# A change to a kernel

A Trainium2 kernel in Tile for eight cores. Each change is traced through the code before it is run; then its result is given, and at the end why.

## The inputs

From the reference program:

~~~python
kernel_name = 'mk_xattn_ffn_d1_seqx_r8_48dec6'
~~~

The reference program's inputs, by name, type and shape, before any split over the cores:

~~~text
x: bfloat16 [64, 64, 128]
ctx_1024: bfloat16 [64, 64, 128]
L0_xattn_Wq: bfloat16 [128, 128]
L0_xattn_bq: bfloat16 [128]
L0_xattn_Wk: bfloat16 [128, 128]
L0_xattn_bk: bfloat16 [128]
L0_xattn_Wv: bfloat16 [128, 128]
L0_xattn_bv: bfloat16 [128]
L0_xattn_Wo: bfloat16 [128, 128]
L0_xattn_bo: bfloat16 [128]
L0_ffn_gate_w: bfloat16 [8, 128]
L0_ffn_w1: bfloat16 [8, 128, 448]
L0_ffn_w2: bfloat16 [8, 448, 128]
L0_ffn_w3: bfloat16 [8, 128, 448]
~~~

## The kernel

This version passes the check below.

~~~python
import ml_dtypes
import numpy as np
import concourse.bass as bass
import concourse.tile as tile
from concourse import mybir
from concourse.libnrt import (
    PhysicalAddress,
    get_dma_mask_from_physical,
    logical_to_physical_core_id,
)
BF = mybir.dt.bfloat16
F32 = mybir.dt.float32
ALU = mybir.AluOpType
ACTF = mybir.ActivationFunctionType
AX = mybir.AxisListType
ENG = mybir.EngineType
NP = 4
EPS = 1e-5
CAP = 20
SCALE = float(1.0 / np.sqrt(8.0))
def input_shard_spec():
    eight = ("core_a", "core_b", "hbm")
    return {"x": (eight, None, None), "ctx_1024": (eight, None, None)}
def _constants():
    i = np.arange(128)
    ident = np.eye(128, dtype=np.float32)
    tri = ((i[:, None] // 64 == i[None, :] // 64) & (i[:, None] <= i[None, :])).astype(np.float32)
    kmask = np.repeat((i[:, None] // 8) % 8 == np.arange(8)[None, :], 64, axis=1).astype(np.float32)
    slot = np.arange(40)
    mine = slot[None, :] // CAP == i[:, None] // 64
    code = np.where(mine, slot[None, :] % CAP + 1, -1).astype(np.float32)
    codes = np.repeat(code[:, :, None], 8, axis=2).reshape(128, 320)
    first = np.concatenate([ident, -ident], axis=1).astype(ml_dtypes.bfloat16)
    third = np.concatenate([tri, codes], axis=1).astype(ml_dtypes.bfloat16)
    return first, kmask.astype(ml_dtypes.bfloat16), third
def kernel(tc, ins, outs):
    nc = tc.nc
    out = outs[0]
    V, S, G, T = nc.vector, nc.scalar, nc.gpsimd, nc.tensor
    first, second, third = _constants()
    c1_dram = nc.inline_tensor(first, name="consts_a")
    c2_dram = nc.inline_tensor(second, name="consts_b")
    c3_dram = nc.inline_tensor(third, name="consts_c")
    with (
        tc.sbuf_pool(name="keep", bufs=1) as keep,
        tc.sbuf_pool(name="work", bufs=2) as work,
        tc.psum_pool(name="psa", bufs=4) as psa,
        tc.psum_pool(name="psm", bufs=2) as psm,
        tc.psum_pool(name="psf", bufs=2) as psf,
    ):
        def bankA(shape, dt=F32):
            return psa.tile(shape, dt, tag="bankA", name="bankA")
        def bankM(shape, dt=F32):
            return psm.tile(shape, dt, tag="bankM", name="bankM")
        def bankF(shape, dt=F32):
            return psf.tile(shape, dt, tag="bankF", name="bankF")
        x_sb = keep.tile([128, NP, 128], BF, name="x_sb")
        c_sb = keep.tile([128, 2, 2, 128], BF, name="c_sb")
        c1 = keep.tile([128, 256], BF, name="c1")
        c2 = keep.tile([128, 512], BF, name="c2")
        c3 = keep.tile([128, 128 + 320], BF, name="c3")
        w_sb = keep.tile([128, 4, 128], BF, name="w_sb")
        bias = keep.tile([128, 3], BF, name="bias")
        bo = keep.tile([1, 128], BF, name="bo")
        gw = keep.tile([8, 128], BF, name="gw")
        w1 = keep.tile([128, 8, 512], BF, name="w1")
        w3 = keep.tile([128, 8, 512], BF, name="w3")
        w2 = keep.tile([128, 8, 4, 128], BF, name="w2")
        def tok(ap):
            return ap.rearrange("b s d -> (b s) d").rearrange("(p t) d -> t p d", t=128)
        def pairs(ap):
            return ap.rearrange("b s d -> (b s) d").rearrange("(h m y) d -> m h y d", m=128, y=2)
        xv, cv = tok(ins["x"]), pairs(ins["ctx_1024"])
        nc.sync.dma_start(out=c1[:], in_=c1_dram[:, :])
        nc.scalar.dma_start(out=c_sb[:], in_=cv)
        nc.sync.dma_start(out=x_sb[:, 0:2], in_=xv[:, 0:2])
        nc.scalar.dma_start(out=w_sb[:, 1, :], in_=ins["L0_xattn_Wk"][:, :])
        nc.sync.dma_start(out=bias[:, 1:2], in_=ins["L0_xattn_bk"][:].unsqueeze(1))
        nc.scalar.dma_start(out=w_sb[:, 0, :], in_=ins["L0_xattn_Wq"][:, :])
        nc.sync.dma_start(out=bias[:, 0:1], in_=ins["L0_xattn_bq"][:].unsqueeze(1))
        nc.sync.dma_start(out=c2[:], in_=c2_dram[:, :])
        nc.sync.dma_start(out=x_sb[:, 2:4], in_=xv[:, 2:4])
        nc.sync.dma_start(out=w_sb[:, 2, :], in_=ins["L0_xattn_Wv"][:, :])
        nc.sync.dma_start(out=w_sb[:, 3, :], in_=ins["L0_xattn_Wo"][:, :])
        nc.sync.dma_start(out=c3[:], in_=c3_dram[:, :])
        nc.gpsimd.dma_start(out=bias[:, 2:3], in_=ins["L0_xattn_bv"][:].unsqueeze(1))
        nc.gpsimd.dma_start(out=bo[:], in_=ins["L0_xattn_bo"][:].unsqueeze(0))
        nc.gpsimd.dma_start(out=gw[:], in_=ins["L0_ffn_gate_w"][:, :])
        for h in range(2):
            e = slice(4 * h, 4 * h + 4)
            nc.sync.dma_start(out=w1[:, e, 0:448], in_=ins["L0_ffn_w1"][e].rearrange("e d f -> d e f"))
            nc.sync.dma_start(out=w3[:, e, 0:448], in_=ins["L0_ffn_w3"][e].rearrange("e d f -> d e f"))
            for q in range(4):
                nc.sync.dma_start(
                    out=w2[:, 4 * h + q, 0:3],
                    in_=ins["L0_ffn_w2"][4 * h + q, 0:384].rearrange("(c p) d -> p c d", p=128),
                )
            nc.sync.dma_start(
                out=w2[0:64, e, 3], in_=ins["L0_ffn_w2"][e, 384:448].rearrange("e p d -> p e d")
            )
        S.preload_act_table_set("natural_log_exp_and_others")
        ident = c1[:, 0:128]
        nident = c1[:, 128:256]
        kmask = c2[:].rearrange("p (j k) -> p j k", j=8)
        tri = c3[:, 0:128]
        codes = c3[:, 128:448].rearrange("p (c e) -> p c e", e=8)
        warm = keep.tile([128, 512], BF, name="warm")
        eps = keep.tile([128, 1], F32, name="eps")
        vbd = keep.tile([128, 8, 8, 2, 9], BF, name="vbd")
        ones = keep.tile([1, 128], BF, name="ones")
        comb = keep.tile([128, NP, 8, 64], BF, name="comb")
        gbuf = [keep.tile([128, 4, 2, 64], BF, name=f"gbuf{k}") for k in range(3)]
        wT = keep.tile([128, 4, 128], BF, name="wT")
        cT = keep.tile([128, NP, 128], BF, name="cT")
        kT = keep.tile([128, NP, 128], BF, name="kT")
        kx = keep.tile([128, 8, 8, 64], BF, name="kx")
        qT = keep.tile([128, NP, 128], BF, name="qT")
        xT = keep.tile([128, NP, 128], BF, name="xT")
        xn = keep.tile([128, NP, 128], BF, name="xn")
        cb = keep.tile([1, 128], BF, name="cb")
        gT = keep.tile([128, 8], BF, name="gT")
        wqT, wkT, wvT, woT = (wT[:, n, :] for n in range(4))
        st1 = keep.tile([128, NP, 6], F32, name="st1")
        mv1 = keep.tile([128, NP, 2], F32, name="mv1")
        rs1 = keep.tile([128, NP], F32, name="rs1")
        x1 = keep.tile([128, NP, 128], BF, name="x1")
        xn2 = keep.tile([128, NP, 128], BF, name="xn2")
        lg = keep.tile([128, NP, 8], F32, name="lg")
        top = keep.tile([128, NP, 8], F32, name="top")
        sel = keep.tile([128, NP, 8], BF, name="sel")
        posk = keep.tile([128, NP, 8], BF, name="posk")
        disp = keep.tile([128, NP, 40, 8], BF, name="disp")
        xd = keep.tile([128, 2, 8, 2, 40], BF, name="xd")
        dl = keep.tile([128, NP, 8], F32, name="dl")
        ex = keep.tile([128, NP, 8], F32, name="ex")
        sm = keep.tile([128, NP], F32, name="sm")
        rsm = keep.tile([128, NP], F32, name="rsm")
        pr = keep.tile([128, NP, 8], BF, name="pr")
        cbT = keep.tile([128, 2, 8, 128], BF, name="cbT")
        ob = keep.tile([128, NP, 128], BF, name="ob")
        gath = keep.tile([128, 2, 8, 2, 128], BF, name="gath")
        def fills():
            V.memset(warm[:], 0.0)
            V.memset(eps[:], EPS)
            V.memset(vbd[:], 0.0)
            for j2 in range(2):
                V.memset(vbd[64 * j2 : 64 * j2 + 64, :, :, j2, 8:9], 1.0)
            V.memset(ones[:], 1.0)
            G.memset(w1[:, :, 448:512], 0.0)
            G.memset(w3[:, :, 448:512], 0.0)
            G.memset(w2[64:128, :, 3], 0.0)
            for g in gbuf:
                G.memset(g[:], 0.0)
            G.memset(comb[:], 0.0)
        def keep_warm(n):
            pz = bankM([128, 512])
            for k in range(n):
                T.matmul(pz[:], warm[:, 0:128], warm[:])
        def load_w(n):
            pw = bankM([128, 128], BF)
            T.transpose(pw[:], w_sb[:, n, :], ident)
            S.copy(wT[:, n], pw[:])
        def load_ctx(h):
            pc = bankF([128, 2, 128], BF)
            for y in range(2):
                T.transpose(pc[:, y, :], c_sb[:, h, y, :], ident)
            V.tensor_copy(
                cT[:, 2 * h : 2 * h + 2].rearrange("d p (b y i) -> d (p b) y i", b=2, y=2),
                pc[:].rearrange("d y (b i) -> d b y i", b=4),
            )
        def keys(p0, p1):
            n = p1 - p0
            pk = bankA([128, n, 128])
            T.matmul(pk[:].rearrange("d p t -> d (p t)"), wkT, cT[:, p0:p1].rearrange("d p t -> d (p t)"))
            S.activation(kT[:, p0:p1], pk[:], ACTF.Identity, bias=bias[:, 1:2])
        def mask_keys(eng, p):
            return eng.tensor_tensor(
                kx[:, 2 * p : 2 * p + 2],
                kT[:, p].rearrange("d (b k) -> d b k", b=2).unsqueeze(2).broadcast_to([128, 2, 8, 64]),
                kmask.unsqueeze(1).broadcast_to([128, 2, 8, 64]),
                ALU.mult,
            )
        def stats1(p0, p1):
            for p in range(p0, p1):
                V.bn_stats(st1[:, p], x_sb[:, p, :])
                V.bn_aggr(mv1[:, p], st1[:, p])
            S.activation(rs1[:, p0:p1], mv1[:, p0:p1, 1], ACTF.Ln, bias=eps[:])
            S.activation(rs1[:, p0:p1], rs1[:, p0:p1], ACTF.Exp, scale=-0.5)
        def norm1(p):
            V.tensor_scalar(
                xn[:, p, :], x_sb[:, p, :], mv1[:, p, 0:1], rs1[:, p : p + 1], ALU.subtract, ALU.mult
            )
        def queries(p0, p1):
            n = p1 - p0
            px = bankF([128, n, 128], BF)
            for p in range(p0, p1):
                T.transpose(px[:, p - p0, :], xn[:, p, :], ident)
            S.copy(xT[:, p0:p1], px[:])
            pq = bankA([128, n, 128])
            T.matmul(pq[:].rearrange("d p t -> d (p t)"), wqT, xT[:, p0:p1].rearrange("d p t -> d (p t)"))
            S.activation(qT[:, p0:p1], pq[:], ACTF.Identity, bias=bias[:, 0:1])
        def values():
            pv = bankA([128, 8, 8, 8])
            for b in range(8):
                cols = cT[:].rearrange("d p t -> d (p t)")[:, 64 * b : 64 * b + 64]
                for j2 in range(2):
                    T.matmul(
                        pv[64 * j2 : 64 * j2 + 64, b],
                        cols,
                        wvT.rearrange("d (h j e) -> d h j e", j=2, e=8)[:, :, j2],
                    )
            for j2 in range(2):
                r = slice(64 * j2, 64 * j2 + 64)
                S.copy(vbd[r, :, :, j2, 0:8], pv[r])
        def out_bias():
            pcb = bankM([1, 128])
            T.matmul(pcb[:], bias[:, 2:3], woT)
            V.tensor_tensor(cb[:], pcb[:], bo[:], ALU.add)
            pg = bankM([128, 8], BF)
            T.transpose(pg[:], gw[:], ident[0:8, 0:8])
            V.tensor_copy(gT[:], pg[:])
        A = [dict() for p in range(NP)]
        def scores(p):
            a = A[p]
            a["sc"] = [bankA([128, 8, 64]) for r in range(2)]
            for b2 in range(2):
                for r in range(2):
                    rows = slice(64 * r, 64 * r + 64)
                    T.matmul(
                        a["sc"][r][64 * b2 : 64 * b2 + 64],
                        qT[rows, p, 64 * b2 : 64 * b2 + 64],
                        kx[rows, 2 * p + b2].rearrange("d j k -> d (j k)"),
                    )
            a["mx"] = work.tile([128, 2, 8], BF, name="mx", tag="mx")
            a["pT"] = work.tile([128, 2, 4, 2, 64], BF, name="pT", tag="pT")
        def maxes(p, r):
            V.tensor_reduce(A[p]["mx"][:, r], A[p]["sc"][r][:], AX.X, ALU.max)
        def scores_t(p):
            a = A[p]
            a["st"] = [bankA([128, 4, 2, 64]) for r in range(2)]
            for jp in range(4):
                for b2 in range(2):
                    for r in range(2):
                        rows = slice(64 * r, 64 * r + 64)
                        T.matmul(
                            a["st"][r][:, jp, b2],
                            kx[rows, 2 * p + b2, 2 * jp : 2 * jp + 2].rearrange("d j k -> d (j k)"),
                            qT[rows, p, 64 * b2 : 64 * b2 + 64],
                            start=jp == 0 and b2 == 0,
                            stop=False,
                        )
        def expo(p, r):
            a = A[p]
            for jp in range(4):
                for j2 in range(2):
                    h = 2 * jp + j2
                    T.matmul(
                        a["st"][r][64 * j2 : 64 * j2 + 64, jp],
                        a["mx"][:, r, h : h + 1].broadcast_to([128, 64]),
                        nident,
                        start=False,
                        stop=jp == 3,
                    )
            S.activation(a["pT"][:, r], a["st"][r][:], ACTF.Exp, scale=SCALE)
        def av(p, r):
            a = A[p]
            if r == 0:
                a["po"] = bankM([128, 8, 2, 9])
            for jp in range(4):
                for b2 in range(2):
                    T.matmul(
                        a["po"][64 * b2 : 64 * b2 + 64, 4 * r + jp],
                        a["pT"][:, r, jp, b2],
                        vbd[:, 2 * p + b2, 4 * r + jp].rearrange("k j d -> k (j d)"),
                    )
        def norm(p):
            a = A[p]
            rec = work.tile([128, 8, 2], F32, name="rec", tag="rec")
            V.reciprocal(rec[:], a["po"][:, :, :, 8])
            a["on"] = work.tile([128, 8, 2, 8], BF, name="on", tag="on")
            V.tensor_tensor(
                a["on"][:],
                a["po"][:, :, :, 0:8],
                rec[:].unsqueeze(3).broadcast_to([128, 8, 2, 8]),
                ALU.mult,
            )
        def turn_o(p):
            a = A[p]
            pot = bankM([128, 128], BF)
            T.transpose(pot[:], a["on"][:].rearrange("q h j d -> q (h j d)"), ident)
            a["oT"] = work.tile([128, 128], BF, name="oT", tag="oT")
            S.copy(a["oT"][:], pot[:])
        def project(p):
            a = A[p]
            a["py"] = bankF([128, 128])
            T.matmul(a["py"][:], ident, x_sb[:, p, :], start=True, stop=False)
            T.matmul(a["py"][:], ones[:], cb[:], start=False, stop=False)
            T.matmul(a["py"][:], a["oT"][:], woT, start=False, stop=True)
        def stats2(p):
            a = A[p]
            st2 = work.tile([128, 6], F32, name="ln_st", tag="ln_st")
            a["mv"] = work.tile([128, 2], F32, name="ln_mv", tag="ln_mv")
            V.bn_stats(st2[:], a["py"][:])
            V.bn_aggr(a["mv"][:], st2[:])
        def rstd2(p):
            a = A[p]
            a["rs"] = work.tile([128, 1], F32, name="ln_rs", tag="ln_rs")
            S.activation(a["rs"][:], a["mv"][:, 1:2], ACTF.Ln, bias=eps[:])
            S.activation(a["rs"][:], a["rs"][:], ACTF.Exp, scale=-0.5)
            S.copy(x1[:, p, :], a["py"][:])
        def norm2(p):
            a = A[p]
            nb = work.tile([128, 1], F32, name="ln_nb", tag="ln_nb")
            V.scalar_tensor_tensor(nb[:], a["mv"][:, 0:1], -1.0, a["rs"][:], ALU.mult, ALU.mult)
            S.activation(xn2[:, p, :], a["py"][:], ACTF.Identity, bias=nb[:], scale=a["rs"][:])
        def turn_x(p):
            a = A[p]
            pxt = bankF([128, 128], BF)
            T.transpose(pxt[:], xn2[:, p, :], ident)
            a["x2T"] = work.tile([128, 128], BF, name="x2T", tag="x2T")
            S.copy(a["x2T"][:], pxt[:])
        def logits(p):
            plg = bankF([128, 8])
            T.matmul(plg[:], A[p]["x2T"][:], gT[:])
            V.tensor_copy(lg[:, p], plg[:])
            V.max(top[:, p, :], lg[:, p, :])
        sh = [128, 2, 8]
        def select(h):
            hp = slice(2 * h, 2 * h + 2)
            V.tensor_tensor(sel[:, hp], lg[:, hp], top[:, hp, 1:2].broadcast_to(sh), ALU.is_ge)
            V.tensor_tensor(dl[:, hp], lg[:, hp], top[:, hp, 0:1].broadcast_to(sh), ALU.subtract)
            S.activation(ex[:, hp], dl[:, hp], ACTF.Exp)
            ppos = bankM([128, 2, 8])
            T.matmul(ppos[:], tri, sel[:, hp])
            V.tensor_tensor(posk[:, hp], ppos[:], sel[:, hp], ALU.mult)
        def dispatch(p):
            V.tensor_tensor(
                disp[:, p],
                posk[:, p].unsqueeze(1).broadcast_to([128, 40, 8]),
                codes,
                ALU.is_equal,
            )
            pd = bankA([128, 40, 8])
            T.matmul(pd[:], xn2[:, p, :], disp[:, p])
            S.copy(xd[:, p // 2, :, p % 2, :], pd[:].rearrange("d c e -> d e c"))
        def probs(h):
            hp = slice(2 * h, 2 * h + 2)
            V.tensor_reduce(sm[:, hp], ex[:, hp], AX.X, ALU.add)
            V.reciprocal(rsm[:, hp], sm[:, hp])
            V.tensor_tensor(pr[:, hp], ex[:, hp], rsm[:, hp].unsqueeze(2).broadcast_to(sh), ALU.mult)
            for p in (2 * h, 2 * h + 1):
                G.tensor_tensor(
                    comb[:, p, :, 0:40],
                    disp[:, p].rearrange("t c e -> t e c"),
                    pr[:, p].unsqueeze(2).broadcast_to([128, 8, 40]),
                    ALU.mult,
                )
        def combine_weights(h):
            pct = bankM([128, 8, 128], BF)
            for p2 in range(2):
                for e in range(8):
                    T.transpose(pct[64 * p2 : 64 * p2 + 64, e, :], comb[:, 2 * h + p2, e, :], ident)
            V.tensor_copy(cbT[:, h], pct[:])
        X = [dict() for k in range(16)]
        PF = [None, None]
        def residual(h):
            PF[h] = [bankF([128, 128]) for p2 in range(2)]
            for p2 in range(2):
                T.matmul(PF[h][p2][:], ident, x1[:, 2 * h + p2, :], start=True, stop=False)
        def hidden(k):
            h, e = divmod(k, 8)
            a = X[k]
            a["h1"] = bankA([128, 4, 80])
            a["h3"] = bankA([128, 4, 80])
            rhs = xd[:, h, e].rearrange("d p c -> d (p c)")
            for c in range(4):
                T.matmul(a["h1"][:, c, :], w1[:, e, 128 * c : 128 * c + 128], rhs)
            for c in range(4):
                T.matmul(a["h3"][:, c, :], w3[:, e, 128 * c : 128 * c + 128], rhs)
        def gate(k):
            a = X[k]
            sl = work.tile([128, 4, 80], BF, name="sl", tag="sl")
            S.activation(sl[:], a["h1"][:], ACTF.Silu)
            a["g"] = gbuf[k % 3]
            V.tensor_tensor(
                a["g"][:, :, :, 0:40],
                a["h3"][:].rearrange("f k (p c) -> f k p c", p=2),
                sl[:].rearrange("f k (p c) -> f k p c", p=2),
                ALU.mult,
            )
        def down(k):
            a, e = X[k], k % 8
            pe = bankM([128, 128])
            for c in range(4):
                T.matmul(
                    pe[:], a["g"][:, c].rearrange("f p c -> f (p c)"), w2[:, e, c, :],
                    start=c == 0, stop=c == 3,
                )
            a["eo"] = work.tile([128, 128], BF, name="eo", tag="eo")
            S.copy(a["eo"][:], pe[:])
        def combine(k):
            h, e = divmod(k, 8)
            for p2 in range(2):
                r = slice(64 * p2, 64 * p2 + 64)
                T.matmul(PF[h][p2][:], cbT[r, h, e, :], X[k]["eo"][r, :], start=False, stop=e == 7)
        def finish(h):
            S.copy(ob[:, 2 * h, :], PF[h][0][:])
            V.tensor_copy(ob[:, 2 * h + 1, :], PF[h][1][:])
        rows = out.rearrange("b s d -> (b s) d").rearrange("(r h p t) d -> t h r p d", r=8, h=2, t=128)
        def gather(cc, h):
            arr = cc.sems[h]
            hp = slice(2 * h, 2 * h + 2)
            for arm in tc.SwitchCoreId([ENG.Pool, ENG.SP], n=256):
                rank = arm.logical % 8
                if rank == 0:
                    nc.sync.dma_start(out=rows[:, h, 0], in_=ob[:, hp])
                    inc = 0
                    for r in range(1, 8):
                        src = logical_to_physical_core_id(
                            arm.logical % 128 + r, arm.node_id_4 & 1, trn_type="TRN2"
                        )
                        inc += get_dma_mask_from_physical(src, arm.pa.phys).bit_count()
                    if h == 0:
                        cc.wait_entry_barrier(synchronizes=[gath[:]])
                    cc.wait_inc(arr, inc, acquire=[gath[:, h]])
                    for p in range(2):
                        nc.sync.dma_start(out=rows[:, h, 1:8, p], in_=gath[:, h, 1:8, p])
                else:
                    root = logical_to_physical_core_id(
                        arm.logical % 128 - rank, arm.node_id_4 & 1, trn_type="TRN2"
                    )
                    to = PhysicalAddress.from_phys(root, node_id=arm.node_id_4)
                    cc.remote_dma(
                        gath[:, h, rank], ob[:, hp], remote_sem=arr, pid=to.pnc, routing_id=to.rid,
                        dma_engine_mask=get_dma_mask_from_physical(arm.pa.phys, root),
                    )
        fills()
        with tc.manual_schedule(engines={ENG.PE, ENG.Activation, ENG.DVE}):
            keep_warm(5)
            load_w(1)
            load_ctx(0)
            load_ctx(1)
            keys(0, 1)
            stats1(0, 1)
            load_w(0)
            keys(1, 2)
            norm1(0)
            queries(0, 1)
            mask_keys(V, 0)
            stats1(1, 2)
            norm1(1)
            scores(0)
            keys(2, 4)
            dve_keys = mask_keys(V, 1)
            queries(1, 2)
            scores_t(0)
            load_w(2)
            for p in (2, 3):
                i = mask_keys(G, p)
                tc.add_manual_dep(
                    i.ins,
                    dve_keys.ins.name,
                    mybir.DependencyInfo(mybir.DependencyClass.Sync, mybir.DependencyReason.DATA),
                    reason="shared port",
                )
            values()
            load_w(3)
            for i in range(NP):
                maxes(i, 0)
                expo(i, 0)
                if i > 0:
                    norm(i - 1)
                    turn_o(i - 1)
                else:
                    stats1(2, 4)
                maxes(i, 1)
                expo(i, 1)
                if i == 0:
                    norm1(2)
                    norm1(3)
                    out_bias()
                if i > 1:
                    norm2(i - 2)
                if i > 0:
                    project(i - 1)
                if i + 1 < NP:
                    scores(i + 1)
                av(i, 0)
                if i == 0:
                    queries(2, 4)
                if i > 0:
                    stats2(i - 1)
                    rstd2(i - 1)
                if i > 1:
                    turn_x(i - 2)
                if i + 1 < NP:
                    scores_t(i + 1)
                av(i, 1)
                if i > 1:
                    logits(i - 2)
            norm(3)
            turn_o(3)
            norm2(2)
            project(3)
            turn_x(2)
            stats2(3)
            rstd2(3)
            logits(2)
            norm2(3)
            select(0)
            turn_x(3)
            dispatch(0)
            dispatch(1)
            logits(3)
            probs(0)
            select(1)
        with tc.collective(replica_groups=[list(range(8))], shared_outs=[gath[:]], sems=2) as cc:
            with tc.manual_schedule(engines={ENG.PE, ENG.Activation, ENG.DVE}):
                residual(0)
                hidden(0)
                dispatch(2)
                dispatch(3)
                hidden(1)
                gate(0)
                probs(1)
                combine_weights(0)
                for k in range(16):
                    if k + 1 < 16:
                        gate(k + 1)
                    down(k)
                    if k + 2 < 16:
                        hidden(k + 2)
                    if k > 0:
                        combine(k - 1)
                    if k == 4:
                        combine_weights(1)
                    if k == 8:
                        finish(0)
                        residual(1)
                combine(15)
                finish(1)
            gather(cc, 0)
            gather(cc, 1)
~~~

## The check

Each version is built for the chip and then run in the instruction-level simulator with its race detector on. The run must end, and the outputs must be finite and agree with the reference within bounds. A version can fail by a data race, a semaphore race, a deadlock, NaN or inf, wrong values, a read of memory that it has not written, or a refusal by the build. The simulator fills memory that was never written with NaN and refuses most reads of bytes that still belong to an earlier tile. Tile gives a tile its slot at its first write; tiles of one tag take their slots in the order in which the code first writes them, while other ready work may be reordered; a deadlock over slots is found when the kernel is built.

## Change 1, to the kernel above

~~~diff
--- before.py
+++ after.py
@@ -25,39 +25,36 @@
     i = np.arange(128)
     ident = np.eye(128, dtype=np.float32)
     tri = ((i[:, None] // 64 == i[None, :] // 64) & (i[:, None] <= i[None, :])).astype(np.float32)
-    kmask = np.repeat((i[:, None] // 8) % 8 == np.arange(8)[None, :], 64, axis=1).astype(np.float32)
+    qmask = ((i[:, None] // 8) % 8 == np.arange(8)[None, :]).astype(np.float32)
     slot = np.arange(40)
     mine = slot[None, :] // CAP == i[:, None] // 64
     code = np.where(mine, slot[None, :] % CAP + 1, -1).astype(np.float32)
     codes = np.repeat(code[:, :, None], 8, axis=2).reshape(128, 320)
-    first = np.concatenate([ident, -ident], axis=1).astype(ml_dtypes.bfloat16)
+    first = np.concatenate([ident, -ident, qmask], axis=1).astype(ml_dtypes.bfloat16)
     third = np.concatenate([tri, codes], axis=1).astype(ml_dtypes.bfloat16)
-    return first, kmask.astype(ml_dtypes.bfloat16), third
+    return first, third
 def kernel(tc, ins, outs):
     nc = tc.nc
     out = outs[0]
     V, S, G, T = nc.vector, nc.scalar, nc.gpsimd, nc.tensor
-    first, second, third = _constants()
+    first, third = _constants()
     c1_dram = nc.inline_tensor(first, name="consts_a")
-    c2_dram = nc.inline_tensor(second, name="consts_b")
-    c3_dram = nc.inline_tensor(third, name="consts_c")
+    c3_dram = nc.inline_tensor(third, name="consts_b")
     with (
         tc.sbuf_pool(name="keep", bufs=1) as keep,
         tc.sbuf_pool(name="work", bufs=2) as work,
-        tc.psum_pool(name="psa", bufs=4) as psa,
-        tc.psum_pool(name="psm", bufs=2) as psm,
-        tc.psum_pool(name="psf", bufs=2) as psf,
+        tc.psum_pool(name="ps", bufs=1) as ps,
     ):
-        def bankA(shape, dt=F32):
-            return psa.tile(shape, dt, tag="bankA", name="bankA")
-        def bankM(shape, dt=F32):
-            return psm.tile(shape, dt, tag="bankM", name="bankM")
-        def bankF(shape, dt=F32):
-            return psf.tile(shape, dt, tag="bankF", name="bankF")
+        turn = {}
+        def bank(kind, shape, dt=F32):
+            ids = {"sc": (0, 1), "st": (2, 3, 4), "m": (5, 6, 7)}.get(kind, (kind,))
+            n = turn.get(kind, 0)
+            turn[kind] = n + 1
+            k = ids[n % len(ids)]
+            return ps.tile(shape, dt, tag=f"bank{k}", name=f"bank{k}")
         x_sb = keep.tile([128, NP, 128], BF, name="x_sb")
         c_sb = keep.tile([128, 2, 2, 128], BF, name="c_sb")
-        c1 = keep.tile([128, 256], BF, name="c1")
-        c2 = keep.tile([128, 512], BF, name="c2")
+        c1 = keep.tile([128, 264], BF, name="c1")
         c3 = keep.tile([128, 128 + 320], BF, name="c3")
         w_sb = keep.tile([128, 4, 128], BF, name="w_sb")
         bias = keep.tile([128, 3], BF, name="bias")
@@ -73,14 +70,14 @@
         xv, cv = tok(ins["x"]), pairs(ins["ctx_1024"])
         nc.sync.dma_start(out=c1[:], in_=c1_dram[:, :])
         nc.scalar.dma_start(out=c_sb[:], in_=cv)
-        nc.sync.dma_start(out=x_sb[:, 0:2], in_=xv[:, 0:2])
-        nc.scalar.dma_start(out=w_sb[:, 1, :], in_=ins["L0_xattn_Wk"][:, :])
+        nc.sync.dma_start(out=w_sb[:, 1, :], in_=ins["L0_xattn_Wk"][:, :])
+        nc.scalar.dma_start(out=x_sb[:, 0:1], in_=xv[:, 0:1])
         nc.sync.dma_start(out=bias[:, 1:2], in_=ins["L0_xattn_bk"][:].unsqueeze(1))
-        nc.scalar.dma_start(out=w_sb[:, 0, :], in_=ins["L0_xattn_Wq"][:, :])
+        nc.sync.dma_start(out=w_sb[:, 0, :], in_=ins["L0_xattn_Wq"][:, :])
         nc.sync.dma_start(out=bias[:, 0:1], in_=ins["L0_xattn_bq"][:].unsqueeze(1))
-        nc.sync.dma_start(out=c2[:], in_=c2_dram[:, :])
+        nc.sync.dma_start(out=x_sb[:, 1:2], in_=xv[:, 1:2])
+        nc.sync.dma_start(out=w_sb[:, 2, :], in_=ins["L0_xattn_Wv"][:, :])
         nc.sync.dma_start(out=x_sb[:, 2:4], in_=xv[:, 2:4])
-        nc.sync.dma_start(out=w_sb[:, 2, :], in_=ins["L0_xattn_Wv"][:, :])
         nc.sync.dma_start(out=w_sb[:, 3, :], in_=ins["L0_xattn_Wo"][:, :])
         nc.sync.dma_start(out=c3[:], in_=c3_dram[:, :])
         nc.gpsimd.dma_start(out=bias[:, 2:3], in_=ins["L0_xattn_bv"][:].unsqueeze(1))
@@ -101,7 +98,7 @@
         S.preload_act_table_set("natural_log_exp_and_others")
         ident = c1[:, 0:128]
         nident = c1[:, 128:256]
-        kmask = c2[:].rearrange("p (j k) -> p j k", j=8)
+        qmask = c1[:, 256:264]
         tri = c3[:, 0:128]
         codes = c3[:, 128:448].rearrange("p (c e) -> p c e", e=8)
         warm = keep.tile([128, 512], BF, name="warm")
@@ -109,7 +106,11 @@
         vbd = keep.tile([128, 8, 8, 2, 9], BF, name="vbd")
         ones = keep.tile([1, 128], BF, name="ones")
         comb = keep.tile([128, NP, 8, 64], BF, name="comb")
-        gbuf = [keep.tile([128, 4, 2, 64], BF, name=f"gbuf{k}") for k in range(3)]
+        gbuf = [keep.tile([128, 2, 2, 64], BF, name=f"gbuf{k}") for k in range(6)]
+        kmask = keep.tile([128, 8, 64], BF, name="kmask")
+        x1f = keep.tile([128, NP, 128], F32, name="x1f")
+        ebase = keep.tile([128, 16], F32, name="ebase")
+        mhalf = keep.tile([128, 1], F32, name="mhalf")
         wT = keep.tile([128, 4, 128], BF, name="wT")
         cT = keep.tile([128, NP, 128], BF, name="cT")
         kT = keep.tile([128, NP, 128], BF, name="kT")
@@ -142,26 +143,28 @@
         def fills():
             V.memset(warm[:], 0.0)
             V.memset(eps[:], EPS)
-            V.memset(vbd[:], 0.0)
+            V.memset(mhalf[:], -0.5)
+            V.memset(ebase[:], float(np.e))
+            V.memset(ones[:], 1.0)
+            G.memset(vbd[:], 0.0)
             for j2 in range(2):
-                V.memset(vbd[64 * j2 : 64 * j2 + 64, :, :, j2, 8:9], 1.0)
-            V.memset(ones[:], 1.0)
+                G.memset(vbd[64 * j2 : 64 * j2 + 64, :, :, j2, 8:9], 1.0)
             G.memset(w1[:, :, 448:512], 0.0)
             G.memset(w3[:, :, 448:512], 0.0)
             G.memset(w2[64:128, :, 3], 0.0)
             for g in gbuf:
                 G.memset(g[:], 0.0)
             G.memset(comb[:], 0.0)
-        def keep_warm(n):
-            pz = bankM([128, 512])
+        def keep_warm(kind, n, cols=512):
+            pz = bank(kind, [128, 512])
             for k in range(n):
-                T.matmul(pz[:], warm[:, 0:128], warm[:])
+                T.matmul(pz[:, 0:cols], warm[:, 0:128], warm[:, 0:cols])
         def load_w(n):
-            pw = bankM([128, 128], BF)
+            pw = bank("m", [128, 128], BF)
             T.transpose(pw[:], w_sb[:, n, :], ident)
             S.copy(wT[:, n], pw[:])
         def load_ctx(h):
-            pc = bankF([128, 2, 128], BF)
+            pc = bank("m", [128, 2, 128], BF)
             for y in range(2):
                 T.transpose(pc[:, y, :], c_sb[:, h, y, :], ident)
             V.tensor_copy(
@@ -170,14 +173,14 @@
             )
         def keys(p0, p1):
             n = p1 - p0
-            pk = bankA([128, n, 128])
+            pk = bank("st", [128, n, 128])
             T.matmul(pk[:].rearrange("d p t -> d (p t)"), wkT, cT[:, p0:p1].rearrange("d p t -> d (p t)"))
             S.activation(kT[:, p0:p1], pk[:], ACTF.Identity, bias=bias[:, 1:2])
         def mask_keys(eng, p):
             return eng.tensor_tensor(
                 kx[:, 2 * p : 2 * p + 2],
                 kT[:, p].rearrange("d (b k) -> d b k", b=2).unsqueeze(2).broadcast_to([128, 2, 8, 64]),
-                kmask.unsqueeze(1).broadcast_to([128, 2, 8, 64]),
+                kmask[:].unsqueeze(1).broadcast_to([128, 2, 8, 64]),
                 ALU.mult,
             )
         def stats1(p0, p1):
@@ -192,15 +195,15 @@
             )
         def queries(p0, p1):
             n = p1 - p0
-            px = bankF([128, n, 128], BF)
+            px = bank("m", [128, n, 128], BF)
             for p in range(p0, p1):
                 T.transpose(px[:, p - p0, :], xn[:, p, :], ident)
             S.copy(xT[:, p0:p1], px[:])
-            pq = bankA([128, n, 128])
+            pq = bank("st", [128, n, 128])
             T.matmul(pq[:].rearrange("d p t -> d (p t)"), wqT, xT[:, p0:p1].rearrange("d p t -> d (p t)"))
             S.activation(qT[:, p0:p1], pq[:], ACTF.Identity, bias=bias[:, 0:1])
         def values():
-            pv = bankA([128, 8, 8, 8])
+            pv = bank("st", [128, 8, 8, 8])
             for b in range(8):
                 cols = cT[:].rearrange("d p t -> d (p t)")[:, 64 * b : 64 * b + 64]
                 for j2 in range(2):
@@ -213,16 +216,16 @@
                 r = slice(64 * j2, 64 * j2 + 64)
                 S.copy(vbd[r, :, :, j2, 0:8], pv[r])
         def out_bias():
-            pcb = bankM([1, 128])
+            pcb = bank("m", [1, 128])
             T.matmul(pcb[:], bias[:, 2:3], woT)
             V.tensor_tensor(cb[:], pcb[:], bo[:], ALU.add)
-            pg = bankM([128, 8], BF)
+            pg = bank("m", [128, 8], BF)
             T.transpose(pg[:], gw[:], ident[0:8, 0:8])
             V.tensor_copy(gT[:], pg[:])
         A = [dict() for p in range(NP)]
         def scores(p):
             a = A[p]
-            a["sc"] = [bankA([128, 8, 64]) for r in range(2)]
+            a["sc"] = [bank("sc", [128, 8, 64]) for r in range(2)]
             for b2 in range(2):
                 for r in range(2):
                     rows = slice(64 * r, 64 * r + 64)
@@ -231,13 +234,13 @@
                         qT[rows, p, 64 * b2 : 64 * b2 + 64],
                         kx[rows, 2 * p + b2].rearrange("d j k -> d (j k)"),
                     )
-            a["mx"] = work.tile([128, 2, 8], BF, name="mx", tag="mx")
-            a["pT"] = work.tile([128, 2, 4, 2, 64], BF, name="pT", tag="pT")
+            a["mx"] = [work.tile([128, 8], BF, name=f"mx{r}", tag=f"mx{r}") for r in range(2)]
+            a["pT"] = [work.tile([128, 4, 2, 64], BF, name=f"pT{r}", tag=f"pT{r}") for r in range(2)]
         def maxes(p, r):
-            V.tensor_reduce(A[p]["mx"][:, r], A[p]["sc"][r][:], AX.X, ALU.max)
+            V.tensor_reduce(A[p]["mx"][r][:], A[p]["sc"][r][:], AX.X, ALU.max)
         def scores_t(p):
             a = A[p]
-            a["st"] = [bankA([128, 4, 2, 64]) for r in range(2)]
+            a["st"] = [bank("st", [128, 4, 2, 64]) for r in range(2)]
             for jp in range(4):
                 for b2 in range(2):
                     for r in range(2):
@@ -249,28 +252,29 @@
                             start=jp == 0 and b2 == 0,
                             stop=False,
                         )
-        def expo(p, r):
+        def less_max(p, r):
             a = A[p]
             for jp in range(4):
                 for j2 in range(2):
                     h = 2 * jp + j2
                     T.matmul(
                         a["st"][r][64 * j2 : 64 * j2 + 64, jp],
-                        a["mx"][:, r, h : h + 1].broadcast_to([128, 64]),
+                        a["mx"][r][:, h : h + 1].broadcast_to([128, 64]),
                         nident,
                         start=False,
                         stop=jp == 3,
                     )
-            S.activation(a["pT"][:, r], a["st"][r][:], ACTF.Exp, scale=SCALE)
+        def expo(p, r):
+            S.activation(A[p]["pT"][r][:], A[p]["st"][r][:], ACTF.Exp, scale=SCALE)
         def av(p, r):
             a = A[p]
             if r == 0:
-                a["po"] = bankM([128, 8, 2, 9])
+                a["po"] = bank("m", [128, 8, 2, 9])
             for jp in range(4):
                 for b2 in range(2):
                     T.matmul(
                         a["po"][64 * b2 : 64 * b2 + 64, 4 * r + jp],
-                        a["pT"][:, r, jp, b2],
+                        a["pT"][r][:, jp, b2],
                         vbd[:, 2 * p + b2, 4 * r + jp].rearrange("k j d -> k (j d)"),
                     )
         def norm(p):
@@ -284,43 +288,48 @@
                 rec[:].unsqueeze(3).broadcast_to([128, 8, 2, 8]),
                 ALU.mult,
             )
-        def turn_o(p):
-            a = A[p]
-            pot = bankM([128, 128], BF)
+        def turn_o(p, copy):
+            a = A[p]
+            pot = bank("m", [128, 128], BF)
             T.transpose(pot[:], a["on"][:].rearrange("q h j d -> q (h j d)"), ident)
             a["oT"] = work.tile([128, 128], BF, name="oT", tag="oT")
-            S.copy(a["oT"][:], pot[:])
-        def project(p):
-            a = A[p]
-            a["py"] = bankF([128, 128])
-            T.matmul(a["py"][:], ident, x_sb[:, p, :], start=True, stop=False)
-            T.matmul(a["py"][:], ones[:], cb[:], start=False, stop=False)
-            T.matmul(a["py"][:], a["oT"][:], woT, start=False, stop=True)
+            copy(a["oT"][:], pot[:])
+        def project(p, copy):
+            py = bank("m", [128, 128])
+            T.matmul(py[:], ident, x_sb[:, p, :], start=True, stop=False)
+            T.matmul(py[:], ones[:], cb[:], start=False, stop=False)
+            T.matmul(py[:], A[p]["oT"][:], woT, start=False, stop=True)
+            copy(x1f[:, p, :], py[:])
+            G.tensor_copy(x1[:, p, :], x1f[:, p, :])
         def stats2(p):
             a = A[p]
             st2 = work.tile([128, 6], F32, name="ln_st", tag="ln_st")
             a["mv"] = work.tile([128, 2], F32, name="ln_mv", tag="ln_mv")
-            V.bn_stats(st2[:], a["py"][:])
+            V.bn_stats(st2[:], x1f[:, p, :])
             V.bn_aggr(a["mv"][:], st2[:])
         def rstd2(p):
             a = A[p]
             a["rs"] = work.tile([128, 1], F32, name="ln_rs", tag="ln_rs")
             S.activation(a["rs"][:], a["mv"][:, 1:2], ACTF.Ln, bias=eps[:])
             S.activation(a["rs"][:], a["rs"][:], ACTF.Exp, scale=-0.5)
-            S.copy(x1[:, p, :], a["py"][:])
+        def rstd2_pool(p):
+            a = A[p]
+            a["rs"] = work.tile([128, 1], F32, name="ln_rs", tag="ln_rs")
+            V.tensor_scalar(a["rs"][:], a["mv"][:, 1:2], EPS, None, ALU.add)
+            G.tensor_tensor(a["rs"][:], a["rs"][:], mhalf[:], ALU.pow)
         def norm2(p):
             a = A[p]
-            nb = work.tile([128, 1], F32, name="ln_nb", tag="ln_nb")
-            V.scalar_tensor_tensor(nb[:], a["mv"][:, 0:1], -1.0, a["rs"][:], ALU.mult, ALU.mult)
-            S.activation(xn2[:, p, :], a["py"][:], ACTF.Identity, bias=nb[:], scale=a["rs"][:])
-        def turn_x(p):
-            a = A[p]
-            pxt = bankF([128, 128], BF)
+            V.tensor_scalar(
+                xn2[:, p, :], x1f[:, p, :], a["mv"][:, 0:1], a["rs"][:], ALU.subtract, ALU.mult
+            )
+        def turn_x(p, copy):
+            a = A[p]
+            pxt = bank("m", [128, 128], BF)
             T.transpose(pxt[:], xn2[:, p, :], ident)
             a["x2T"] = work.tile([128, 128], BF, name="x2T", tag="x2T")
-            S.copy(a["x2T"][:], pxt[:])
+            copy(a["x2T"][:], pxt[:])
         def logits(p):
-            plg = bankF([128, 8])
+            plg = bank("m", [128, 8])
             T.matmul(plg[:], A[p]["x2T"][:], gT[:])
             V.tensor_copy(lg[:, p], plg[:])
             V.max(top[:, p, :], lg[:, p, :])
@@ -328,19 +337,28 @@
         def select(h):
             hp = slice(2 * h, 2 * h + 2)
             V.tensor_tensor(sel[:, hp], lg[:, hp], top[:, hp, 1:2].broadcast_to(sh), ALU.is_ge)
+            ppos = bank("m", [128, 2, 8])
+            T.matmul(ppos[:], tri, sel[:, hp])
             V.tensor_tensor(dl[:, hp], lg[:, hp], top[:, hp, 0:1].broadcast_to(sh), ALU.subtract)
+            V.tensor_tensor(posk[:, hp], ppos[:], sel[:, hp], ALU.mult)
+        def exp_probs(h):
+            hp = slice(2 * h, 2 * h + 2)
             S.activation(ex[:, hp], dl[:, hp], ACTF.Exp)
-            ppos = bankM([128, 2, 8])
-            T.matmul(ppos[:], tri, sel[:, hp])
-            V.tensor_tensor(posk[:, hp], ppos[:], sel[:, hp], ALU.mult)
-        def dispatch(p):
+        def exp_probs_pool(h):
+            hp = slice(2 * h, 2 * h + 2)
+            G.tensor_tensor(
+                ex[:, hp].rearrange("t p e -> t (p e)"), ebase[:],
+                dl[:, hp].rearrange("t p e -> t (p e)"), ALU.pow,
+            )
+        def slots(p):
             V.tensor_tensor(
                 disp[:, p],
                 posk[:, p].unsqueeze(1).broadcast_to([128, 40, 8]),
                 codes,
                 ALU.is_equal,
             )
-            pd = bankA([128, 40, 8])
+        def dispatch(p):
+            pd = bank("m", [128, 40, 8])
             T.matmul(pd[:], xn2[:, p, :], disp[:, p])
             S.copy(xd[:, p // 2, :, p % 2, :], pd[:].rearrange("d c e -> d e c"))
         def probs(h):
@@ -355,8 +373,8 @@
                     pr[:, p].unsqueeze(2).broadcast_to([128, 8, 40]),
                     ALU.mult,
                 )
-        def combine_weights(h):
-            pct = bankM([128, 8, 128], BF)
+        def combine_weights(h, kind):
+            pct = bank(kind, [128, 8, 128], BF)
             for p2 in range(2):
                 for e in range(8):
                     T.transpose(pct[64 * p2 : 64 * p2 + 64, e, :], comb[:, 2 * h + p2, e, :], ident)
@@ -364,14 +382,14 @@
         X = [dict() for k in range(16)]
         PF = [None, None]
         def residual(h):
-            PF[h] = [bankF([128, 128]) for p2 in range(2)]
+            PF[h] = [bank(p2, [128, 128]) for p2 in range(2)]
             for p2 in range(2):
                 T.matmul(PF[h][p2][:], ident, x1[:, 2 * h + p2, :], start=True, stop=False)
         def hidden(k):
             h, e = divmod(k, 8)
             a = X[k]
-            a["h1"] = bankA([128, 4, 80])
-            a["h3"] = bankA([128, 4, 80])
+            a["h1"] = bank(2 + 2 * (k % 2), [128, 4, 80])
+            a["h3"] = bank(3 + 2 * (k % 2), [128, 4, 80])
             rhs = xd[:, h, e].rearrange("d p c -> d (p c)")
             for c in range(4):
                 T.matmul(a["h1"][:, c, :], w1[:, e, 128 * c : 128 * c + 128], rhs)
@@ -379,30 +397,35 @@
                 T.matmul(a["h3"][:, c, :], w3[:, e, 128 * c : 128 * c + 128], rhs)
         def gate(k):
             a = X[k]
-            sl = work.tile([128, 4, 80], BF, name="sl", tag="sl")
-            S.activation(sl[:], a["h1"][:], ACTF.Silu)
-            a["g"] = gbuf[k % 3]
-            V.tensor_tensor(
-                a["g"][:, :, :, 0:40],
-                a["h3"][:].rearrange("f k (p c) -> f k p c", p=2),
-                sl[:].rearrange("f k (p c) -> f k p c", p=2),
-                ALU.mult,
-            )
+            a["g"] = []
+            for u in range(2):
+                sl = work.tile([128, 2, 80], BF, name=f"sl{u}", tag=f"sl{u}")
+                S.activation(sl[:], a["h1"][:, 2 * u : 2 * u + 2], ACTF.Silu)
+                g = gbuf[2 * (k % 3) + u]
+                V.tensor_tensor(
+                    g[:, :, :, 0:40],
+                    a["h3"][:, 2 * u : 2 * u + 2].rearrange("f k (p c) -> f k p c", p=2),
+                    sl[:].rearrange("f k (p c) -> f k p c", p=2),
+                    ALU.mult,
+                )
+                a["g"].append(g)
         def down(k):
             a, e = X[k], k % 8
-            pe = bankM([128, 128])
+            pe = bank(6 + k % 2, [128, 128])
             for c in range(4):
                 T.matmul(
-                    pe[:], a["g"][:, c].rearrange("f p c -> f (p c)"), w2[:, e, c, :],
+                    pe[:], a["g"][c // 2][:, c % 2].rearrange("f p c -> f (p c)"), w2[:, e, c, :],
                     start=c == 0, stop=c == 3,
                 )
-            a["eo"] = work.tile([128, 128], BF, name="eo", tag="eo")
+            a["eo"] = eos[k % 8]
             S.copy(a["eo"][:], pe[:])
-        def combine(k):
-            h, e = divmod(k, 8)
-            for p2 in range(2):
-                r = slice(64 * p2, 64 * p2 + 64)
-                T.matmul(PF[h][p2][:], cbT[r, h, e, :], X[k]["eo"][r, :], start=False, stop=e == 7)
+        def combine(ks):
+            for k in ks:
+                h, e = divmod(k, 8)
+                for p2 in range(2):
+                    r = slice(64 * p2, 64 * p2 + 64)
+                    T.matmul(PF[h][p2][:], cbT[r, h, e, :], X[k]["eo"][r, :], start=False, stop=e == 7)
+        eos = [keep.tile([128, 128], BF, name=f"eo{k}") for k in range(8)]
         def finish(h):
             S.copy(ob[:, 2 * h, :], PF[h][0][:])
             V.tensor_copy(ob[:, 2 * h + 1, :], PF[h][1][:])
@@ -435,26 +458,29 @@
                         dma_engine_mask=get_dma_mask_from_physical(arm.pa.phys, root),
                     )
         fills()
-        with tc.manual_schedule(engines={ENG.PE, ENG.Activation, ENG.DVE}):
-            keep_warm(5)
+        MAN = {ENG.PE, ENG.Activation, ENG.DVE, ENG.Pool}
+        with tc.manual_schedule(engines=MAN):
+            keep_warm("sc", 5)
+            V.tensor_copy(kmask[:], qmask.unsqueeze(2).broadcast_to([128, 8, 64]))
+            load_ctx(0)
             load_w(1)
-            load_ctx(0)
+            stats1(0, 1)
+            keys(0, 1)
+            load_w(0)
             load_ctx(1)
-            keys(0, 1)
-            stats1(0, 1)
-            load_w(0)
-            keys(1, 2)
             norm1(0)
             queries(0, 1)
             mask_keys(V, 0)
+            keys(1, 2)
             stats1(1, 2)
+            keys(2, 4)
+            scores(0)
+            scores_t(0)
             norm1(1)
-            scores(0)
-            keys(2, 4)
+            queries(1, 2)
+            maxes(0, 0)
+            load_w(2)
             dve_keys = mask_keys(V, 1)
-            queries(1, 2)
-            scores_t(0)
-            load_w(2)
             for p in (2, 3):
                 i = mask_keys(G, p)
                 tc.add_manual_dep(
@@ -463,81 +489,101 @@
                     mybir.DependencyInfo(mybir.DependencyClass.Sync, mybir.DependencyReason.DATA),
                     reason="shared port",
                 )
+            less_max(0, 0)
+            expo(0, 0)
+            maxes(0, 1)
             values()
+            stats1(2, 4)
             load_w(3)
             for i in range(NP):
-                maxes(i, 0)
-                expo(i, 0)
-                if i > 0:
-                    norm(i - 1)
-                    turn_o(i - 1)
-                else:
-                    stats1(2, 4)
-                maxes(i, 1)
-                expo(i, 1)
+                if i + 1 < NP:
+                    scores(i + 1)
+                less_max(i, 1)
                 if i == 0:
                     norm1(2)
                     norm1(3)
                     out_bias()
+                    queries(2, 4)
+                if i > 0:
+                    norm(i - 1)
+                if i > 1:
+                    stats2(i - 2)
+                    rstd2(i - 2)
+                expo(i, 1)
+                av(i, 0)
+                if i > 0:
+                    turn_o(i - 1, S.copy)
+                if i > 2:
+                    logits(i - 3)
+                if i + 1 < NP:
+                    scores_t(i + 1)
+                    maxes(i + 1, 0)
                 if i > 1:
                     norm2(i - 2)
                 if i > 0:
-                    project(i - 1)
+                    project(i - 1, S.copy)
+                if i > 1:
+                    turn_x(i - 2, S.copy)
                 if i + 1 < NP:
-                    scores(i + 1)
-                av(i, 0)
-                if i == 0:
-                    queries(2, 4)
-                if i > 0:
-                    stats2(i - 1)
-                    rstd2(i - 1)
-                if i > 1:
-                    turn_x(i - 2)
-                if i + 1 < NP:
-                    scores_t(i + 1)
+                    less_max(i + 1, 0)
+                    maxes(i + 1, 1)
+                    expo(i + 1, 0)
                 av(i, 1)
-                if i > 1:
-                    logits(i - 2)
+            logits(1)
             norm(3)
-            turn_o(3)
-            norm2(2)
-            project(3)
-            turn_x(2)
-            stats2(3)
-            rstd2(3)
-            logits(2)
-            norm2(3)
             select(0)
-            turn_x(3)
+            turn_o(3, V.tensor_copy)
+            stats2(2)
+            rstd2(2)
+            exp_probs(0)
+            S.preload_act_table_set("silu_and_others")
+            slots(0)
+            slots(1)
+            project(3, V.tensor_copy)
             dispatch(0)
             dispatch(1)
+            stats2(3)
+            rstd2_pool(3)
+            norm2(2)
+            turn_x(2, S.copy)
+            probs(0)
+            logits(2)
+            hidden(0)
+            norm2(3)
+            turn_x(3, V.tensor_copy)
             logits(3)
-            probs(0)
             select(1)
         with tc.collective(replica_groups=[list(range(8))], shared_outs=[gath[:]], sems=2) as cc:
-            with tc.manual_schedule(engines={ENG.PE, ENG.Activation, ENG.DVE}):
-                residual(0)
-                hidden(0)
-                dispatch(2)
-                dispatch(3)
+            with tc.manual_schedule(engines=MAN):
                 hidden(1)
                 gate(0)
-                probs(1)
-                combine_weights(0)
+                slots(2)
+                slots(3)
+                exp_probs_pool(1)
                 for k in range(16):
                     if k + 1 < 16:
                         gate(k + 1)
                     down(k)
                     if k + 2 < 16:
                         hidden(k + 2)
-                    if k > 0:
-                        combine(k - 1)
-                    if k == 4:
-                        combine_weights(1)
+                    if k == 0:
+                        dispatch(2)
+                        dispatch(3)
+                    if k == 2:
+                        combine_weights(0, 0)
+                        residual(0)
+                    if k == 5:
+                        combine(range(0, 4))
+                        probs(1)
                     if k == 8:
+                        combine(range(4, 8))
                         finish(0)
+                    if k == 9:
+                        combine_weights(1, 0)
                         residual(1)
-                combine(15)
+                    if k == 13:
+                        combine(range(8, 12))
+                combine(range(12, 16))
                 finish(1)
             gather(cc, 0)
             gather(cc, 1)
~~~

### Trace

**1. The diff, hunk by hunk.**
- Constants: the 512-column `kmask` constant becomes 8 columns `qmask` in `first`. `c1` grows to 264 columns, `c2` goes, and `third` is renamed `consts_b`.
- PSUM: three pools (4+2+2 slots) become one pool with `bufs=1` and tags `bank0`..`bank7`, chosen by `bank(kind, ...)` through counters in `turn`.
- Loads: `x_sb` and `w_sb` loads are reordered and `x_sb[:, 0:2]` is split.
- New SBUF: `kmask`, `x1f`, `ebase`, `mhalf`, six half-size `gbuf`, eight `eo`. The `vbd` fill moves to Pool.
- `mx` and `pT` are split per `r`; `expo` is split into `less_max` and `expo`.
- `project` copies to `x1f`, and Pool makes `x1`. `norm2` moves to DVE.
- `rstd2_pool` and `exp_probs_pool` use `ALU.pow` on Pool.
- `dispatch` loses its comparison to `slots`. `gate` works in halves. `combine` takes a range.
- Main: the whole order changes, and Pool joins the manual engines.

**2. New names before their first read.** `V.tensor_copy(kmask[:], qmask...)` precedes `mask_keys(V, 0)`, and `qmask` is `c1[:, 256:264]`, written by the `c1` load. `ident` and `nident` keep their columns. `mhalf` and `ebase` are filled in `fills()`. `x1f[:, p]` is written by `copy(x1f[:, p, :], py[:])` before `stats2(p)`. `disp[:, p]` is written by `slots(p)` before `dispatch(p)`. The split `x_sb` loads cover 0:1, 1:2 and 2:4. Each read has its writer.

**3. The rule for the new banks.** Each `bank{k}` tag has one slot. The next tile of a tag can take the slot at its first write only after every access of the previous tile. In a block with manual PE, Activation and DVE order, that is safe only if no access of the old tile stands behind something that needs the new one. Each kind has to be counted.

**4. Kind "sc", ids (0, 1).** `keep_warm` takes n=0, bank 0. `scores(0)` takes n=1, 2: `sc[0]` in bank 1, `sc[1]` in bank 0. `scores(1)` takes 1 and 0 again. Both of `maxes(0, 0)` and `maxes(0, 1)` are issued before the loop, so `scores(1)` at i=0 finds both banks read out. At i=1, `scores(2)` follows `maxes(1, 0)` and `maxes(1, 1)` of trip 0. At i=3 no scores are issued. This kind is in order.

**5. Kind "st", ids (2, 3, 4), in call order.**
- `keys(0, 1)`: n=0, bank 2.
- `queries(0, 1)`: n=1, bank 3.
- `keys(1, 2)`: n=2, bank 4.
- `keys(2, 4)`: n=3, bank 2.
- `scores_t(0)`: n=4, bank 3 for `st[0]`; n=5, bank 4 for `st[1]`.
- `queries(1, 2)`: n=6, bank 2.
- `values()`: n=7, bank 3.
- `queries(2, 4)` at i=0: n=8, bank 4.

Is bank 3 free for `values()`? `less_max(0, 0)` and `expo(0, 0)` stand before it, and `expo(0, 0)` is the last access of `st[0]`. That closes for n=7.

**6. Is bank 4 free for n=8?** Its holder is `A[0]["st"][1]`. Its accesses are the `scores_t(0)` matmuls, `less_max(0, 1)` and `expo(0, 1)`. Trip i=0 runs:

`scores(1)`, `less_max(0, 1)`, `norm1(2)`, `norm1(3)`, `out_bias()`, `queries(2, 4)`, then `expo(i, 1)`, `av(0, 0)`.

So `expo(0, 1)`, which reads bank 4, stands after `queries(2, 4)`. Inside `queries(2, 4)`:
- PE: two transposes into `px`.
- Activation: `S.copy(xT[:, p0:p1], px[:])`.
- PE: `T.matmul(pq[:]...)`, the first write of the new bank 4 tile.
- Activation: `S.activation(qT[:, p0:p1], pq[:], ...)`.

On Activation the manual order is `S.copy(xT)`, `S.activation(qT)`, `expo(0, 1)`. The PE matmul into `pq` needs the release of `st[1]`, which needs `expo(0, 1)`. That sits behind `S.activation(qT)`, which reads `pq` and so needs the PE matmul. The three form a cycle.

**7. Can anything break the cycle?** Could Activation run `expo(0, 1)` early? `MAN` contains `ENG.Activation`, so the written order holds, and the Trainium skill's PSUM page says ScalarE queues are strict FIFO. Could `pq` take another bank? `ids[n % len(ids)]` is fixed at the call and `bufs=1` gives the tag one slot. Is the count off by one? `bank("st", ...)` stands only in `keys`, `queries`, `values` and `scores_t`. Before n=8 these are called 3, 2, 1 and 1 times, with two tiles from `scores_t`: 3+2+1+2 = 8. The index 8 % 3 = 2 gives bank 4, and 5 % 3 = 2 gives bank 4 as well. The cycle stands and depends on no timing.

**8. Kind "m", ids (5, 6, 7), up to that point.** `load_ctx(0)` 5, `load_w(1)` 6, `load_w(0)` 7, `load_ctx(1)` 5, `px` 6, `px` 7, `load_w(2)` 5, `load_w(3)` 6, `out_bias` 7 then 5, `px` of `queries(2, 4)` 6, `po` of `av(0, 0)` 7. Each earlier tile has its copy out before the reuse. At i=1, `po` takes 5, `turn_o(0)` 6, `project(0)` 7, and `norm(0)` has read bank 7 by then. No second cycle appears here.

**9. The expert loop.** `hidden(k)` takes banks 2, 3 or 4, 5 by parity. At trip k, `gate(k)` has already read the banks that `hidden(k+2)` takes. `down(k)` takes 6 or 7, with its copy right behind. `eos[0]` is rewritten by `down(8)`, after `combine(range(0, 4))` at k=5; `eos[4]` is rewritten at k=12, after the combine at k=8. `combine_weights(0, 0)` leaves bank 0 through `V.tensor_copy` before `residual(0)`. `finish(0)` at k=8 precedes `combine_weights(1, 0)` at k=9. All in order.

**10. Operands on Pool.** `G.tensor_copy(x1, x1f)`, `G.tensor_tensor(..., ALU.pow)` and the `vbd` memsets touch only SBUF, which respects the rule that GpSimd cannot reach PSUM. Whether Pool accepts `pow`, the Trainium skill does not say, so a refusal by the build remains a small possibility.

**11. Weighing.** The slot cycle on `bank4` between the `pq` matmul of `queries(2, 4)`, the `qT` activation and `expo(0, 1)` holds on every schedule that keeps the manual order. It should be met while the build places slots, before any simulation. The `pow` operand is only a possible fault. The forecast is a deadlock over the PSUM slot `bank4`.

Verdict before the run: it deadlocks (chance of passing: 3 in 100).

### Result

The version deadlocked.

~~~text
concourse.bass_interp.DeadlockException: Deadlock detected!
Tile bank4_371 (needed by I-372, InstMatmult from kernel.py::203) is waiting for a slot of tag 'bank4' (without tag= or offset=, a tile's tag is its name) of pool 'ps' (bufs=1); all of that tag's slots are held by bank4_272.
If the tiles on a line above must be live at the same time, raise bufs= for their tag or give some of them another tag.
Core 0, ins I-373, InstActivation from kernel.py::204 deadlocked waiting for instruction I-372, InstMatmult from kernel.py::203 to complete in instruction I-373
Core 0, ins I-374, InstActivation from kernel.py::268 deadlocked waiting for instruction I-373, InstActivation from kernel.py::204 to start in instruction I-374
Core 0, ins I-376, InstMatmult from kernel.py::275 deadlocked waiting for instruction I-372, InstMatmult from kernel.py::203 to start in instruction I-376
Core 0, ins I-377, InstMatmult from kernel.py::275 deadlocked waiting for instruction I-376, InstMatmult from kernel.py::275 to start in instruction I-377
Core 0, ins I-378, InstMatmult from kernel.py::275 deadlocked waiting for instruction I-376, InstMatmult from kernel.py::275 to start in instruction I-378
Core 0, ins I-380, InstMatmult from kernel.py::275 deadlocked waiting for instruction I-379, InstMatmult from concourse/kernel
~~~

## Trying a fix

Step 6 found this fault: tile bank4_371 is the `pq` of `queries(2, 4)`, its matmul I-372 waits for the slot of bank4_272, which is `A[0]["st"][1]`; I-373 is the `qT` activation, and I-374 is `expo(0, 1)`, held behind it.

~~~diff
--- before.py
+++ after.py
@@ -48,5 +48,5 @@
         turn = {}
         def bank(kind, shape, dt=F32):
-            ids = {"sc": (0, 1), "st": (2, 3, 4), "m": (5, 6, 7)}.get(kind, (kind,))
+            ids = {"sc": (0, 1), "st": (2, 3, 4), "m": (6, 7)}.get(kind, (kind,))
             n = turn.get(kind, 0)
             turn[kind] = n + 1
@@ -270,5 +270,5 @@
             a = A[p]
             if r == 0:
-                a["po"] = bank("m", [128, 8, 2, 9])
+                a["po"] = bank(5, [128, 8, 2, 9])
             for jp in range(4):
                 for b2 in range(2):
@@ -504,5 +504,4 @@
                     norm1(3)
                     out_bias()
-                    queries(2, 4)
                 if i > 0:
                     norm(i - 1)
@@ -511,4 +510,6 @@
                     rstd2(i - 2)
                 expo(i, 1)
+                if i == 0:
+                    queries(2, 4)
                 av(i, 0)
                 if i > 0:
~~~

With `queries(2, 4)` behind `expo(0, 1)`, bank 4 is free for `pq`. A second cycle would follow at i=2: `turn_x(0)` would take bank 5 from `po`, which `av(2, 1)` still writes. So `po` gets bank 5 alone, free after each `norm(i - 1)`, and kind "m" alternates over 6 and 7; recounted, every earlier tile is read first. `pow` on Pool and the never simulated numbers remain the risk. Chance of passing: 80 in 100.

The patched version passed the check.

The run confirms that the patched version is free of both cycles and has right numbers; it was not run on a chip. The patch cures the fault. It gives up the third bank of kind "m" and the early place of `queries(2, 4)`. No run tested the bank 5 hunk alone, so the second cycle rests on the count. "`po` gets bank 5 alone" is too strong: `h3` of each odd `hidden(k)` takes bank 5 too, after `norm(3)`.

## Why change 1 failed

The rule comes from the message: a tag with `bufs=1` has one slot, and a new tile gets it only after the last access of its holder. Where the engines keep a written order, that last access must not stand behind anything that needs the new tile. In the original kernel `queries(2, 4)` stood after `expo(0, 1)`, and its `pq` came from a pool of four slots.

The same rule covers the second cycle, found by count: `po` stays live from `av(i, 0)` to `norm(i)`, so a rotation over three banks must not come round to it in between. The original gave `turn_x` a tile of another pool than that of `po`.

On a chip. The build stops while the instructions are being ordered, so no program exists and nothing reaches a chip.

The trace in hindsight. The forecast was right. Steps 5 and 6 decided it.

No cycle appears in trips 0 and 1 for kind "m", as step 8 has it, but the count stops there. In trip i=2 the failing "m" count gives `po` of `av(2, 0)` tile 15, `turn_o(1)` 16, `project(1)` 17 and `turn_x(0)` 18. Both 15 and 18 fall on bank 5, while `av(2, 1)` and `norm(2)` still need `po`: a second cycle, which no run showed by itself. The patched version removes it with `bank(5, [128, 8, 2, 9])` and `"m": (6, 7)`.

Step 10's doubt over `ALU.pow` is settled for the check: the patched version keeps it, builds and passes.

To carry over. When a change gives tiles other slots, as a rotating counter over `bufs=1` tags does, or reorders manually scheduled engines, number every tile of each kind through every loop trip. Check that no access of the previous holder, read or write, stands in the written order behind anything that needs the new tile, directly or through another engine.
